# A change to a kernel

A Trainium2 kernel in raw Bass. Each change is traced through the code before it is run; then its result is given, and at the end why.

## The inputs

From the reference program:

~~~python
kernel_name = 'mk_vit_tower_d1_tok_img256_r4_616a53'
~~~

The reference program's inputs, by name, type and shape:

~~~text
x: float32 [32, 64, 64, 1]
L0_tok_p_w: float32 [32, 3]
L0_tok_p_b: float32 [32]
L0_tok_fw: float32 [4, 2, 32, 32, 12, 12, 2]
L0_tok_w1_w: float32 [4, 32, 32]
L0_tok_w1_b: float32 [4, 32]
L0_tok_w2_w: float32 [4, 32, 32]
L0_tok_w2_b: float32 [4, 32]
L0_tok_q1_w: float32 [4, 32]
L0_tok_q1_b: float32 [4]
L0_tok_q2_w: float32 [1, 4]
L0_tok_q2_b: float32 [1]
L0_attn_Wq: float32 [64, 512]
L0_attn_bq: float32 [512]
L0_attn_Wk: float32 [64, 512]
L0_attn_bk: float32 [512]
L0_attn_Wv: float32 [64, 512]
L0_attn_bv: float32 [512]
L0_attn_Wu: float32 [512, 64]
L0_attn_bu: float32 [64]
L0_ffn_Wq_pk: float32 [64, 512]
L0_ffn_pk_keys: float32 [2, 64, 8, 32]
L0_ffn_Wq: float32 [64, 512]
L0_ffn_keys_table: float32 [32768, 64]
L0_ffn_values_table: float32 [32768, 64]
L0_ffn_Wo: float32 [512, 64]
~~~

## The kernel

This version passes the check below. Parts that the changes do not touch are left out, as marked.

~~~python
from contextlib import ExitStack
import numpy as np
import concourse.bass as bass
from concourse import mybir
ALU = mybir.AluOpType
ACT = mybir.ActivationFunctionType
AX = mybir.AxisListType
F32 = mybir.dt.float32
U32 = mybir.dt.uint32
P = 128
B, S = 32, 64
C = 32
L = 4
M1 = 12
GB = 4
G = B // GB
HE = 8
K = 16
NK = 64
NKV = NK * NK
MID = 4
J = M1 * M1
XP = S // 2
BANK = 512
PAIRS = [(a, K // (a + 1)) for a in range(K)]
NC = sum(n for _, n in PAIRS)
RING = 4
PIECES = 2 * HE
FY, FX = 2 * 2 * M1, 3 * 2 * M1
PAD = 96
CODE = 64
CODE_AT = 7
ROUND = 2.0 ** 23
BIG = 1e30
LOWEST = -3e38
EPS = 1e-5
def shape_constants():
# ... lines 38 to 73 left out
    strict = np.tile(np.where(j >= i, -BIG, 0.0), (2, 1))
    causal = np.tile(np.where(j > i, -BIG, 0.0), (2, 1))
    rows = np.tile((np.arange(S) > 0) * 1.0, 2)[:, None]
# ... lines 77 to 79 left out
    code = np.tile(((np.arange(HE)[:, None] * float(NKV) + 1) * CODE + first[None] + CODE_AT).reshape(1, HE * K), (P, 1))
    first = np.tile(first * 1.0, (P, 1))
    iota = np.tile(np.arange(K) - float(CODE_AT), (P, 1))
# ... lines 83 to 89 left out
CONST_AT, CONST = shape_constants()
PE_STEPS = ["mid", "image", "h1", "x1", "x2", "qpk", "sims0", "sims1"]
ACT_STEPS = ["mid", "sd1", "x1", "sd2", "x2", "qpk", "sims0", "sims1"]
DVE_STEPS = ["image", "h1", "var1", "xn1", "h2", "var2", "xn2"]
ATT_PE = [["q0", "q1", "q2", "q3", "k0", "k1", "k2", "k3", "v0", "v1", "scores", "pT0", "pT1", "o", "y"],
          ["q0", "q1", "q2", "q3", "k0", "k1", "k2", "k3", "scores", "pT0", "pT1", "o", "y"]]
ATT_ACT = [["q0", "q1", "q2", "q3", "v0", "v1", "exp", "pT", "oT"], ["q0", "q1", "q2", "q3", "exp", "pT", "oT"]]
ATT_DVE = [["k0", "k1", "k2", "k3", "shifted", "prob", "pT", "oT"], ["k0", "k1", "k2", "k3", "shifted", "prob"]]
BANKS = [dict(q=(2, 3, 4, 5), k=(6, 7, 2, 3), v=(4, 5), scores=6, pT=6, o=0, y=5),
         dict(q=(4, 5, 6, 7), k=(2, 3, 4, 5), scores=0, pT=0, o=2, y=4)]
def wait_apart(eng, sem, value, turns):
    eng.wait_ge(sem, value)
    if not isinstance(value, int):
        eng.sem_inc(turns, 1)
def reached(eng, sem, steps, name, turn, apart_from=None):
    value = turn * len(steps) + steps.index(name) + 1
    if apart_from is None:
        eng.wait_ge(sem, value)
    else:
        wait_apart(eng, sem, value, apart_from)
def strided(t, start, dims, rows=(0, P)):
    pitch = 1
    for n in t.shape[1:]:
        pitch *= n
    return bass.AP(tensor=t, offset=start + rows[0] * pitch,
                   ap=[[pitch, rows[1] - rows[0]]] + [[a, b] for a, b in dims])
BY_ACT = [0, 1, 2, 3, 11, 12, 13, 14]
DVE_SEQ = 19
RANK_SEQ = 58
LAST_SEQ = 5
class Steps:
    def __init__(self, sem, per, turn):
        self.sem, self.per, self.turn, self.n = sem, per, turn, 0
    def add(self, ins):
        ins.then_inc(self.sem, 1)
        self.n += 1
    def so_far(self, eng):
        eng.wait_ge(self.sem, self.turn * self.per + self.n)
    def so_far_apart(self, eng, turns):
        wait_apart(eng, self.sem, self.turn * self.per + self.n, turns)
    def close(self):
        assert self.n == self.per, (self.sem, self.n)
def build(nc, x, const, w2s, w1s, fw, b1, b2, w2q, q1t, q2c, q2b, wq, wk, wv, wu, bu, wpk, pk, wq2, wo, table, out):
    ctx = ExitStack()
    with ctx:
        def sb(name, n, dt=F32):
            return ctx.enter_context(nc.sbuf_tensor(name, [P, n], dt))
        def sem(name):
            return ctx.enter_context(nc.semaphore(name))
        cst = sb("cst", CONST.shape[1])
        def const_of(name, rows=(0, P)):
            o, n = CONST_AT[name]
            return cst[rows[0]:rows[1], o:o + n]
        ident = const_of("ident")
        w2_all, w1_all = sb("w2_all", L * C), sb("w1_all", L * P)
        w2_now, w1_now, q_now = sb("w2_now", C), sb("w1_now", P), sb("q_now", C)
        q_all = sb("q_all", (L + 1) * C)
        fw_now = sb("fw_now", J * C)
        b1_all, b2_all = sb("b1_all", L * C), sb("b2_all", L * 16)
        q1_s, q2_s, q2b_s, q2blk = sb("q1_s", MID), sb("q2_s", 1), sb("q2b_s", 1), sb("q2blk", 16)
        wq_s, wk_s, wv_s, wpk_s, wq2_s = (sb(n, HE * S) for n in ("wq_s", "wk_s", "wv_s", "wpk_s", "wq2_s"))
        wu_s, wo_s, bu_s = sb("wu_s", 4 * S), sb("wo_s", 4 * S), sb("bu_s", S)
# ... lines 152 to 157 left out
        vk = sb("vk", 3 * 2 * J)
        modes = sb("modes", J * 16)
        mixed = sb("mixed", 576)
        mixT = sb("mixT", M1 * P)
        zx = sb("zx", 16 * P)
        zxT = sb("zxT", 16 * P)
        mid = sb("mid", 2 * BANK)
        hT = sb("hT", GB * S)
        h1, h2, h2p = sb("h1", 2 * S), sb("h2", 2 * S), sb("h2p", 2 * S)
        zero = sb("zero", C)
        stat, mv, rs, xn = sb("stat", 12), sb("mv", 4), sb("rs", 10), sb("xn", 2 * S)
        xT, xT2, xT2p = sb("xT", GB * S), sb("xT2", GB * S), sb("xT2p", GB * S)
        NQ = HE * GB * S
# ... lines 171 to 182 left out
        den = sb("den", 2 * HE)
        steps, posf, code, whole, base, behind, place, found, row = [
            sims2[:, HE * NC + i * HE * K:HE * NC + (i + 1) * HE * K] for i in (0, 1, 2, 3, 0, 2, 1, 3, 2)]
        idx = sb("idx", 2 * HE * K, U32)
        wts = sb("wts", 2 * HE * K)
        ring = sb("ring", RING * K * P)
        w2q_s = ring
        kv = sb("kv", 2 * HE * P)
        kvp = sb("kvp", HE * P)
        kv_of = [kvp[:, :], kv[:, HE * P:2 * HE * P]]
        res = sb("res", 2 * S)
        ps = ctx.enter_context(nc.psum_tensor("ps", [P, 8, BANK], F32))
        loaded, built, slots, gath = sem("loaded"), sem("built"), sem("slots_free"), [sem(f"gathered{i}") for i in range(RING)]
        memz = sem("zeroed")
        pe_turns, dve_turns, pool_turns = sem("pe_turns"), sem("dve_turns"), sem("pool_turns")
        qall_pe = sem("qall_pe")
        img_sem, img_done = sem("image_in"), sem("image_ready")
        fw_sem, staged = sem("fw_in"), sem("layer_weights")
        a_full, a_act = sem("ux_full"), sem("ux_act")
        t1_full, t1_act = sem("pix_full"), sem("pix_act")
        t2_full, t2_act = sem("uxT_full"), sem("uxT_act")
        v_full, v_act = sem("vk_full"), sem("vk_act")
        q_full = sem("mid_layer")
        c_full, c_done, c_seq = sem("modes_full"), sem("modes_done"), sem("modes_seq")
        m_full, m_act = sem("mixed_full"), sem("mixed_act")
        e_full, e_act, e_dve, e_seq = sem("mixT_full"), sem("mixT_act"), sem("mixT_dve"), sem("mixT_seq")
        f_full, f_act, f_dve = sem("zx_full"), sem("zx_act"), sem("zx_dve")
        t3_full, t3_act, t3_dve = sem("zxT_full"), sem("zxT_act"), sem("zxT_dve")
        r_full, r_act, r_dve = sem("relu_full"), sem("relu_act"), sem("relu_dve")
        l1_full, l1_act, l1_dve = sem("last_full"), sem("last_act"), sem("last_dve")
        pe_step, act_step, dve_step = sem("pe_step"), sem("act_step"), sem("dve_step")
        att = [dict(pe=sem(f"att{i}_pe"), act=sem(f"att{i}_act"), dve=sem(f"att{i}_dve")) for i in range(2)]
        piece_seq, idx_ready = sem("piece_seq"), sem("idx_ready")
        att_seq = [sem("att0_seq"), sem("att1_seq")]
        dve_seq, rank_seq = sem("dve_seq"), sem("rank_seq")
        top_ready, exp_done, weighed, scaled = sem("top_ready"), sem("exp_done"), sem("weighed"), sem("rows_scaled")
        saved, kv_saved, out_ready, stored = sem("tokens_saved"), sem("kv_saved"), sem("out_ready"), sem("stored")
        cleared = sem("images_cleared")
        N_LOADS = 18
        def ux_tile(t):
            return (strided(ux, t * 32, [(2, 16), (P, M1), (1, 2)]),
                    strided(ps, (2 + t) * BANK, [(2 * M1, 16), (2, M1), (1, 2)]))
        def vk_tile(t):
            return (strided(vk, t * 6, [(1, 6), (J, 6), (M1, M1)]),
                    strided(ps, (2 + t) * BANK, [(FX, 6), (M1, 6), (1, M1)]))
        def mixed_tile(t):
            return (strided(mixed, t * 24, [(4, 6), (48, 12), (1, 4)]),
                    strided(ps, (6 + t) * BANK, [(48, 6), (4, 12), (1, 4)]))
        def mixT_tile(k):
            r = (0, 4 * M1)
            return (strided(mixT, k * BANK, [(P, 4), (C, GB), (1, C)], r),
                    strided(ps, (2 + k) * BANK, [(C, 4), (P, GB), (1, C)], r))
        def zx_tile(k):
            return (strided(zx, k * 8, [(2, 4), (32, S), (1, 2)]),
                    strided(ps, (5 + k) * BANK, [(P, 4), (2, S), (1, 2)]))
        def pixT_tile(t):
            return (strided(pixT, (t // 2 * 8 + t % 2) * P, [(2 * P, 4), (1, P)]),
                    strided(ps, (6, 7, 2, 3, 4, 5, 6, 7)[t] * BANK, [(P, 4), (1, P)]))
        def oT_tile(i, b2):
            return (strided(oT[i], b2 * S, [(P, 2), (2 * P, 4), (1, S)]),
                    strided(ps, (BANKS[i]["o"] + b2) * BANK, [(4 * S, 2), (S, 4), (1, S)]))
        block = ctx.enter_context(nc.Block())
        @block.sync
        def _(sp):
            loads = [(cst[:, :], const), (w2_all[:, :], w2s), (b2_all[0:2 * C, :], b2), (w2q_s[0:C + 1, 0:(2 * L + 1) * P], w2q),
                     (q1_s[0:C + 1, :], q1t), (q2_s[:, :], q2c), (q2b_s[:, :], q2b), (b1_all[0:1, :], b1),
                     (wq_s[0:S + 1, :], wq), (wk_s[0:S + 1, :], wk), (wv_s[0:S + 1, :], wv), (wpk_s[0:S + 1, :], wpk),
                     (wq2_s[0:S + 1, :], wq2), (wu_s[:, :], wu), (wo_s[:, :], wo), (bu_s[:, :], bu), (pk_s[:, :], pk),
                     (w1_all[:, :], w1s)]
            assert len(loads) == N_LOADS
            sp.dma_start(img_in[:, :], x[0]).then_inc(img_sem, 16)
            for dst, src in loads:
                sp.dma_start(dst, src).then_inc(loaded, 16)
            def layer_weights(g):
                with sp.Fori(1, L) as l:
                    sp.wait_ge(m_full, (g * L + l) * 2)
                    sp.dma_start(fw_now[:, :], fw[bass.ds(l, 1)].rearrange("a p n -> (a p) n")).then_inc(fw_sem, 16)
            sp.dma_start(fw_now[:, :], fw[0]).then_inc(fw_sem, 16)
            with sp.Fori(1, G) as g:
                layer_weights(g - 1)
                sp.wait_ge(m_full, g * L * 2)
                sp.dma_start(fw_now[:, :], fw[0]).then_inc(fw_sem, 16)
                sp.wait_ge(img_done, g)
                sp.dma_start(img_in[:, :], x[bass.ds(g, 1)].rearrange("a p n -> (a p) n")).then_inc(img_sem, 16)
            layer_weights(G - 1)
        @block.tensor
        def _(pe):
            def mm(out_, lhsT, rhs, start=True, stop=True, **kw):
                return nc.tensor.matmul(out_, lhsT, rhs, start=start, stop=stop, **kw)
            def turned(out_, in_, rows=P):
                return nc.tensor.transpose(out_, in_, ident[0:rows, 0:rows])
            def pix_tile(c, bank, sem_):
                for i in range(4):
                    xp = 4 * c + i
                    last = turned(ps[:, bank, i * P:(i + 1) * P], pixT[:, xp * P:(xp + 1) * P])
                last.then_inc(sem_, 1)
            def mid_layer(weights, last):
                for c in range(8):
                    q = c % 4
                    ins = mm(ps[32 * q:32 * q + 32, c // 4, :], weights, pix[:, c * BANK:(c + 1) * BANK],
                             start=False, stop=last, skip_group_check=True)
                return ins
            def layer(n):
                for xp in range(XP):
                    t, i = divmod(xp, 8)
# ... lines 288 to 333 left out
                for kx in range(M1):
                    if kx % 6 == 0:
                        pe.wait_ge(c_done, n * 2 + kx // 6 + 1)
                    for ky in range(M1):
                        j, q = kx * M1 + ky, ky % 4
                        at = ((kx % 6) * 3 + ky // 4) * 16
                        ins = mm(ps[32 * q:32 * q + 32, 6 + kx // 6, at:at + 16], fw_now[:, j * C:(j + 1) * C],
                                 modes[:, j * 16:(j + 1) * 16], skip_group_check=True)
                    if kx % 6 == 5:
                        ins.then_inc(m_full, 1)
# ... lines 344 to 351 left out
                for ky in range(M1):
                    kyi, q = divmod(ky, 4)
                    ins = mm(ps[:, 5 + kyi, q * P:(q + 1) * P],
                             mixT[:, ky * P:(ky + 1) * P], const_of("iv"))
                    if q == 3:
                        ins.then_inc(f_full, 1)
# ... lines 358 to 375 left out
            def tokenizer(g):
                pe.wait_ge(img_done, g + 1)
                for c in range(8):
                    q = c % 4
                    mm(ps[32 * q:32 * q + 32, c // 4, 0:16], zero[:, 0:C], zero[:, 0:16], start=True, stop=False,
                       skip_group_check=True)
                with pe.Fori(0, L) as l:
                    layer(g * L + l)
            def queries(i, turn):
                X, W = ((xT, wq_s), (xT2p, wq2_s))[i]
                for t in range(4):
                    for h in (2 * t, 2 * t + 1):
                        ins = mm(ps[0:S, BANKS[i]["q"][t], (h % 2) * 256:(h % 2 + 1) * 256], W[0:S + 1, h * S:(h + 1) * S],
                                 X[0:S + 1, :])
                    ins.then_inc(att[i]["pe"], 1)
# ... lines 391 to 403 left out
            def values(turn):
                for t in range(2):
                    reached(pe, att[0]["act"], ATT_ACT[0], f"q{2 + t}", turn)
                    mm(ps[:, BANKS[0]["v"][t], :], xT[0:S + 1, t * P:(t + 1) * P], wv_s[0:S + 1, :]).then_inc(att[0]["pe"], 1)
            def scores(i, turn):
                reached(pe, att[i]["act"], ATT_ACT[i], "q3", turn)
                reached(pe, att[i]["dve"], ATT_DVE[i], "k3", turn, pe_turns)
                for hp in range(4):
                    for b in range(GB):
                        for h2 in range(2):
                            c = (2 * hp + h2) * GB * S + b * S
                            ins = mm(ps[S * h2:S * h2 + S, BANKS[i]["scores"] + hp // 2,
                                        (hp % 2) * 256 + b * S:(hp % 2) * 256 + (b + 1) * S],
                                     qT[i][:, c:c + S], kT[i][:, c:c + S], skip_group_check=True)
                ins.then_inc(att[i]["pe"], 1)
            def turned_probs(i, turn):
                reached(pe, att[i]["dve"], ATT_DVE[i], "prob", turn)
                for k in range(8):
                    ins = turned(ps[:, BANKS[i]["pT"] + k // 4, (k % 4) * P:(k % 4 + 1) * P],
                                 zxT[:, sc_at[i] + k * P:sc_at[i] + (k + 1) * P])
                    if k % 4 == 3:
                        ins.then_inc(att[i]["pe"], 1)
            def weighted(i, turn):
# ... lines 427 to 429 left out
                for hp in range(4):
                    for bp in range(2):
                        for h2 in range(2):
                            for b2 in range(2):
                                r = slice(S * b2, S * b2 + S)
                                h = 2 * hp + h2
                                v = vv[r, bp * 512 + h * S:bp * 512 + (h + 1) * S] if i == 0 else \
                                    kv_of[bp][r, h * P + S:(h + 1) * P]
                                ins = mm(ps[S * h2:S * h2 + S, BANKS[i]["o"] + b2, (bp * 4 + hp) * S:(bp * 4 + hp + 1) * S], v,
# ... lines 439 to 441 left out
            def result(i, turn):
                if i == 0:
                    reached(pe, att[i]["dve"], ATT_DVE[i], "oT", turn)
                reached(pe, att[i]["act"], ATT_ACT[i], "oT", turn)
                W = (wu_s, wo_s)[i]
                for bp in range(2):
                    for hp in range(4):
                        ins = mm(ps[:, BANKS[i]["y"], bp * S:(bp + 1) * S], oT[i][:, (hp * 2 + bp) * P:(hp * 2 + bp + 1) * P],
                                 W[:, hp * S:(hp + 1) * S], start=(hp == 0), stop=(hp == 3), skip_group_check=True)
                ins.then_inc(att[i]["pe"], 1)
            def features_down(g, name):
                reached(pe, dve_step, DVE_STEPS, name, g, pe_turns)
                for t in range(2):
                    ins = turned(ps[0:S, 6, t * P:(t + 1) * P], xn[:, t * S:(t + 1) * S])
                ins.then_inc(pe_step, 1)
            def group(g, g_last):
# ... lines 458 to 460 left out
                for c in range(8):
# ... lines 462 to 464 left out
                    pix_tile(c, (2, 3, 4, 5, 6, 7, 2, 3)[c], l1_full)
                if g_last is not None:
                    pe.wait_ge(l1_act, g * 4 + 3)
                    pe.wait_ge(l1_dve, g * 4 + 3)
# ... lines 469 to 471 left out
                pe.wait_ge(l1_dve, g * 4 + 4)
                mid_layer(q_all[:, L * C:(L + 1) * C], True).then_inc(pe_step, 1)
                if g_last is not None:
                    pe.wait_ge(kv_saved, g_last + 1)
                    wait_apart(pe, slots, RING + (g_last + 1) * PIECES, pe_turns)
                    keys(1, g_last)
                if g_last is not None:
                    reached(pe, att[1]["act"], ATT_ACT[1], "q2", g_last)
                reached(pe, act_step, ACT_STEPS, "mid", g)
                for i in range(8):
                    ins = mm(ps[:, 6, i * 16:(i + 1) * 16], mid[:, i * P:(i + 1) * P], q2blk[:, :])
                ins.then_inc(pe_step, 1)
                if g_last is not None:
                    scores(1, g_last)
                reached(pe, dve_step, DVE_STEPS, "image", g, pe_turns)
# ... lines 487 to 494 left out
                scores(0, g)
                if g_last is not None:
                    turned_probs(1, g_last)
                    weighted(1, g_last)
                turned_probs(0, g)
                weighted(0, g)
                result(0, g)
                if g_last is not None:
                    result(1, g_last)
                features_down(g, "xn2")
                reached(pe, act_step, ACT_STEPS, "x2", g)
                for c in range(4):
                    ins = mm(ps[:, 2 + c // 2, (c % 2) * 256:(c % 2 + 1) * 256], wpk_s[0:S + 1, c * P:(c + 1) * P], xT2[0:S + 1, :])
                ins.then_inc(pe_step, 1)
                if g_last is not None:
                    pe.wait_ge(out_ready, g_last + 1)
                reached(pe, act_step, ACT_STEPS, "qpk", g)
                for t in range(2):
                    for c in range(4):
                        ins = mm(ps[:, 4 + 2 * t + c // 2, (c % 2) * 256:(c % 2 + 1) * 256],
                                 qpk[:, c * 256 + t * P:c * 256 + (t + 1) * P], pk_s[:, c * 256:(c + 1) * 256])
                    ins.then_inc(pe_step, 1)
                reached(pe, act_step, ACT_STEPS, "sims0", g, pe_turns)
            pe.wait_ge(loaded, 16 * N_LOADS)
            for s in range(1, L + 1):
                mm(ps[:, 2, s * MID:(s + 1) * MID], w2q_s[0:C + 1, s * P:(s + 1) * P], q1_s[0:C + 1, :],
                   skip_group_check=True)
            for k, s in enumerate([0] + list(range(L + 1, 2 * L + 1))):
                ins = mm(ps[:, 2, 0:MID], w2q_s[0:C + 1, s * P:(s + 1) * P], q1_s[0:C + 1, :],
                         start=(k == 0), stop=(k == L), skip_group_check=True)
            ins.then_inc(qall_pe, 1)
            pe.wait_ge(built, 1)
            group(0, None)
            group(1, None)
            with pe.Fori(2, G) as g:
                group(g, g - 2)
            reached(pe, act_step, ACT_STEPS, "sims1", G - 1)
            for turn in (G - 2, G - 1):
                pe.wait_ge(saved, turn + 1)
                if turn == G - 1:
                    pe.wait_ge(out_ready, turn)
                queries(1, turn)
                pe.wait_ge(kv_saved, turn + 1)
                pe.wait_ge(slots, RING + (turn + 1) * PIECES)
                keys(1, turn)
# ... lines 540 to 544 left out
        def _(act):
            def copy(out_, in_, func=ACT.Copy, **kw):
                return nc.scalar.activation(out_, in_, func, **kw)
            def bank(b, n=BANK, rows=(0, P)):
                return ps[rows[0]:rows[1], b, 0:n]
            def layer(g, l, work):
                n = g * L + l
                copy(w2_now[:, :], w2_all[:, l * C:(l + 1) * C]).then_inc(staged, 1)
                copy(w1_now[:, :], w1_all[:, l * P:(l + 1) * P]).then_inc(staged, 1)
                copy(q_now[:, :], q_all[:, l * C:(l + 1) * C]).then_inc(staged, 1)
                def pix_tile(c):
                    act.wait_ge(t1_full, n * 8 + c + 1)
                    copy(pix[:, c * BANK:(c + 1) * BANK], bank((6, 7, 5, 6, 7, 4, 6, 7)[c])).then_inc(t1_act, 1)
                for t in range(4):
                    act.wait_ge(a_full, n * 4 + t + 1)
                    copy(*ux_tile(t)).then_inc(a_act, 1)
                pix_tile(0)
                for t in range(3):
                    act.wait_ge(t2_full, n * 3 + t + 1)
                    copy(uxT[:, t * BANK:(t + 1) * BANK], bank(2 + t)).then_inc(t2_act, 1)
                pix_tile(1)
                pix_tile(2)
                for t in range(2):
                    act.wait_ge(v_full, n * 2 + t + 1)
                    copy(*vk_tile(t)).then_inc(v_act, 1)
                for c in range(3, 8):
                    pix_tile(c)
                work()
                for t in range(2):
                    act.wait_ge(m_full, n * 2 + t + 1)
                    copy(*mixed_tile(t)).then_inc(m_act, 1)
                act.wait_ge(e_full, n * 3 + 2)
                copy(*mixT_tile(1)).then_inc(e_act, 1)
                for k in (0, 2):
                    act.wait_ge(f_full, n * 3 + k + 1)
                    copy(*zx_tile(k)).then_inc(f_act, 1)
                for t in (1, 3):
                    act.wait_ge(t3_full, n * 4 + t + 1)
                    copy(zxT[:, t * BANK:(t + 1) * BANK], bank(2 + t)).then_inc(t3_act, 1)
                for t in (0, 2, 4, 6):
                    act.wait_ge(r_full, n * 8 + t + 1)
                    copy(*pixT_tile(t), ACT.Relu).then_inc(r_act, 1)
            def weigh(turn, t):
                act.wait_ge(top_ready, turn * 2 + t + 1)
                nc.scalar.activation(top[:, :], top[:, :], ACT.Exp).then_inc(exp_done, 1)
            def clear_images():
                copy(pixT[:, :], strided(zero, 0, [(0, XP * P)]))
                copy(modes[:, :], strided(zero, 0, [(0, J * 16)])).then_inc(cleared, 1)
            def draw_grid(g):
                act.wait_ge(cleared, g + 1)
                for k in range(3):
                    copy(strided(pixT, k + 1, [(P, XP), (C, GB)]), strided(cst, CONST_AT["grid"][0] + k, [(3, XP), (0, GB)]))
            def tokenizer(g, g_rank, g_last):
                act.wait_ge(img_sem, 16 * g + 16)
                copy(strided(pixT, 0, [(C, XP * GB)]), img_in[:, :]).then_inc(img_done, 1)
                for l in range(L):
                    if l == 0 and g_last is not None:
                        save_keys(g_last)
                    if l % 2 and g_rank is not None:
                        weigh(g_rank, l // 2)
                    layer(g, l, lambda: weigh_rows((g_last, g_rank)[l // 2], BY_ACT[2 * l - 4:][:2]))
            def weigh_rows(turn, ks):
                if turn is None:
                    return
                for k in ks:
                    slot = k % RING
                    act.wait_ge(weighed, turn * 2 + k // HE + 1)
                    act.wait_ge(gath[slot], (turn * (PIECES // RING) + k // RING + 1) * K * 16)
                    for m in range(K):
                        rows = ring[:, (slot * K + m) * P:(slot * K + m + 1) * P]
                        ins = nc.scalar.activation(rows, rows, ACT.Copy, scale=wts[:, k * K + m:k * K + m + 1])
                    ins.then_inc(scaled, 1)
            def deviation(g, i):
                reached(act, dve_step, DVE_STEPS, f"var{i}", g)
                nc.scalar.activation(rs[:, 0:2], rs[:, 2:4], ACT.Sqrt).then_inc(act_step, 1)
                reached(act, pe_step, PE_STEPS, f"x{i}", g)
                copy((xT, xT2)[i - 1][0:S, :], bank(6, 256, (0, S))).then_inc(act_step, 1)
            def save_keys(turn):
                act.wait_ge(slots, RING + turn * PIECES + HE)
                copy(kvp[:, :], kv[:, 0:HE * P]).then_inc(kv_saved, 1)
            def queries(i, turn, ts=range(4)):
                for t in ts:
                    reached(act, att[i]["pe"], ATT_PE[i], f"q{t}", turn)
                    copy(qT[i][:, t * BANK:(t + 1) * BANK], bank(BANKS[i]["q"][t], BANK, (0, S)),
                         scale=float(S) ** -0.5).then_inc(att[i]["act"], 1)
            def values(turn):
                for t in range(2):
                    reached(act, att[0]["pe"], ATT_PE[0], f"v{t}", turn)
                    copy(vv[:, t * BANK:(t + 1) * BANK], bank(BANKS[0]["v"][t])).then_inc(att[0]["act"], 1)
            def exp(i, turn):
                reached(act, att[i]["dve"], ATT_DVE[i], "shifted", turn)
                s = zxT[:, sc_at[i]:sc_at[i] + 2 * BANK]
                nc.scalar.activation(s, s, ACT.Exp).then_inc(att[i]["act"], 1)
            def turned_probs(i, turn):
                if i == 0:
                    reached(act, att[i]["pe"], ATT_PE[i], "pT0", turn)
                    copy(pT[i][:, 0:BANK], bank(BANKS[i]["pT"])).then_inc(att[i]["act"], 1)
                else:
                    reached(act, att[i]["pe"], ATT_PE[i], "pT1", turn)
                    copy(pT[i][:, 0:2 * BANK], ps[:, BANKS[i]["pT"]:BANKS[i]["pT"] + 2, :].rearrange("p a b -> p (a b)")
                         ).then_inc(att[i]["act"], 1)
            def weighted(i, turn):
                reached(act, att[i]["pe"], ATT_PE[i], "o", turn)
                if i == 1:
                    copy(*oT_tile(i, 1))
                copy(*oT_tile(i, 0)).then_inc(att[i]["act"], 1)
            def group(g, g_rank, g_last):
                tokenizer(g, g_rank, g_last)
                for c in (0, 2, 4, 6):
                    act.wait_ge(l1_full, g * 8 + c + 1)
                    copy(pix[:, c * BANK:(c + 1) * BANK], bank((2, 3, 4, 5, 6, 7, 2, 3)[c])).then_inc(l1_act, 1)
                if g_last is not None:
                    queries(1, g_last, range(3))
                reached(act, pe_step, PE_STEPS, "mid", g)
                copy(mid[:, :], ps[:, 0:2, :].rearrange("p a b -> p (a b)"), ACT.Relu).then_inc(act_step, 1)
                if g_last is not None:
                    queries(1, g_last, [3])
                deviation(g, 1)
                if g_last is not None:
                    exp(1, g_last)
                queries(0, g)
                values(g)
                if g_last is not None:
                    turned_probs(1, g_last)
                exp(0, g)
                if g_last is not None:
                    weighted(1, g_last)
                turned_probs(0, g)
                clear_images()
                weighted(0, g)
                draw_grid(g + 1)
                deviation(g, 2)
                reached(act, pe_step, PE_STEPS, "qpk", g)
                copy(qpk[:, 0:2 * BANK], ps[:, 2:4, :].rearrange("p a b -> p (a b)")).then_inc(act_step, 1)
                for t in range(2):
                    reached(act, pe_step, PE_STEPS, f"sims{t}", g)
                    copy(sims[:, t * 2 * BANK:(t + 1) * 2 * BANK],
                         ps[:, 4 + 2 * t:6 + 2 * t, :].rearrange("p a b -> p (a b)")).then_inc(act_step, 1)
                if g_last is not None:
                    store(g_last)
            def store(turn):
                act.wait_ge(out_ready, turn + 1)
                act.dma_start(out[bass.ds(turn, 1)].rearrange("a t p n -> p (a t) n"),
                              res[:, :].rearrange("p (t n) -> p t n", t=2)).then_inc(stored, 16)
            act.wait_ge(built, 1)
            clear_images()
            draw_grid(0)
            group(0, None, None)
            group(1, 0, None)
            with act.Fori(2, G) as g:
                group(g, g - 1, g - 2)
            weigh(G - 1, 0)
            save_keys(G - 2)
            weigh_rows(G - 2, BY_ACT[4:])
            weigh(G - 1, 1)
            for turn in (G - 2, G - 1):
                queries(1, turn)
                exp(1, turn)
                turned_probs(1, turn)
                weighted(1, turn)
                store(turn)
                if turn == G - 2:
                    weigh_rows(G - 1, BY_ACT[:4])
                    save_keys(G - 1)
                    weigh_rows(G - 1, BY_ACT[4:])
            act.wait_ge(stored, 16 * G + 16)
        @block.vector
        def _(dve):
            v = nc.vector
            def bank(b, n=BANK, rows=(0, P)):
                return ps[rows[0]:rows[1], b, 0:n]
            def relu(out_, in_):
                return v.tensor_scalar(out_, in_, 0.0, None, ALU.max)
            def piece(k, turn):
                slot = k % RING
                if k in BY_ACT:
                    dve.wait_ge(scaled, turn * len(BY_ACT) + BY_ACT.index(k) + 1)
                else:
                    mine = [i for i in range(PIECES) if i not in BY_ACT]
                    dve.wait_ge(gath[slot], (turn * (PIECES // RING) + k // RING + 1) * K * 16)
                    rows = strided(ring, slot * K * P, [(P, K), (1, P)])
                    v.tensor_tensor(rows, rows, strided(wts, k * K, [(1, K), (0, P)]), ALU.mult).then_inc(piece_seq, 1)
                    dve.wait_ge(piece_seq, turn * len(mine) + mine.index(k) + 1)
                v.tensor_reduce(kv[:, k * P:(k + 1) * P], strided(ring, slot * K * P, [(1, P), (P, K)]), AX.X,
                                ALU.add).then_inc(slots, 1)
            def layer(g, l, work):
                n = g * L + l
                v.tensor_tensor(modes[0:2 * C, 0:16], modes[0:2 * C, 0:16], b2_all[0:2 * C, l * 16:(l + 1) * 16],
                                ALU.add).then_inc(c_seq, 1)
                work(0)
                dve.wait_ge(c_seq, n + 1)
                dve.wait_ge(c_full, n + 1)
                for part in range(2):
                    for h in range(2):
                        r = (64 * h, 64 * h + 64)
                        m = strided(modes, part * J // 2 * 16 + 2 * h, [(4, GB), (1, 2), (16, J // 2)], r)
                        ins = v.tensor_tensor(m, m, strided(ps, 2 * BANK + part * J // 2, [(BANK, GB), (J, 2), (1, J // 2)], r),
                                              ALU.add)
                    ins.then_inc(c_done, 1)
                work(1)
                dve.wait_ge(e_full, n * 3 + 1)
                v.tensor_copy(*mixT_tile(0)).then_inc(e_seq, 1)
                dve.wait_ge(e_seq, n + 1)
                m = strided(mixT, 0, [(C, GB), (1, C)], (0, 1))
                v.tensor_tensor(m, m, strided(b1_all, l * C, [(0, GB), (1, C)], (0, 1)), ALU.add).then_inc(e_dve, 1)
                dve.wait_ge(e_full, n * 3 + 3)
                v.tensor_copy(*mixT_tile(2)).then_inc(e_dve, 1)
                dve.wait_ge(f_full, n * 3 + 2)
                v.tensor_copy(*zx_tile(1)).then_inc(f_dve, 1)
                for t in (0, 2):
                    dve.wait_ge(t3_full, n * 4 + t + 1)
                    v.tensor_copy(zxT[:, t * BANK:(t + 1) * BANK], bank(2 + t)).then_inc(t3_dve, 1)
                for t in (1, 3, 5, 7):
                    dve.wait_ge(r_full, n * 8 + t + 1)
                    relu(*pixT_tile(t)).then_inc(r_dve, 1)
# ... lines 760 to 783 left out
            def keys(i, turn, ts=range(4)):
                for t in ts:
                    reached(dve, att[i]["pe"], ATT_PE[i], f"k{t}", turn)
                    v.tensor_copy(kT[i][:, t * BANK:(t + 1) * BANK], bank(BANKS[i]["k"][t], BANK, (0, S))
                                  ).then_inc(att[i]["dve"], 1)
            def masked(i, turn, seq):
                reached(dve, att[i]["pe"], ATT_PE[i], "scores", turn)
                rows = strided(zxT, sc_at[i], [(S, 16), (1, S)])
                o = CONST_AT[("strict", "causal")[i]][0]
                seq.add(v.tensor_tensor(rows, strided(ps, BANKS[i]["scores"] * BANK, [(S, 16), (1, S)]),
                                        strided(cst, o, [(0, 16), (1, S)]), ALU.add))
                seq.so_far(dve)
                seq.add(v.tensor_reduce(red[:, 48 * i:48 * i + 16], rows, AX.X, ALU.max))
                seq.so_far(dve)
                v.tensor_tensor(rows, rows, strided(red, 48 * i, [(1, 16), (0, S)]), ALU.subtract).then_inc(att[i]["dve"], 1)
            def probabilities(i, turn, seq):
                rows = strided(zxT, sc_at[i], [(S, 16), (1, S)])
                total, inverse = red[:, 48 * i + 16:48 * i + 32], red[:, 48 * i + 32:48 * i + 48]
                reached(dve, att[i]["act"], ATT_ACT[i], "exp", turn)
                seq.add(v.tensor_reduce(total, rows, AX.X, ALU.add))
                seq.so_far(dve)
                seq.add(v.reciprocal(inverse, total))
                seq.so_far(dve)
                if i == 0:
                    seq.add(v.tensor_scalar(inverse, inverse, const_of("rows")[:, 0:1], None, ALU.mult))
                    seq.so_far(dve)
                v.tensor_tensor(rows, rows, strided(red, 48 * i + 32, [(1, 16), (0, S)]), ALU.mult).then_inc(att[i]["dve"], 1)
            def rank(t, g, seq):
# ... lines 812 to 884 left out
                hot3 = strided(oneh, 0, [(K * K, HE), (K, K), (1, K)])
                per_pair = lambda i: strided(sims2, HE * NC + i * HE * K, [(1, HE * K), (0, K)])
                seq.so_far(dve)
                seq.add(v.tensor_tensor(hot, per_pair(1), strided(cst, CONST_AT["first"][0], [(0, HE * K), (1, K)]), ALU.is_ge))
# ... lines 889 to 923 left out
            def group(g, g_rank, g_last):
                seq = Steps(dve_seq, DVE_SEQ, g)
                rseq = Steps(rank_seq, RANK_SEQ, g_rank)
                seq0, seq1 = Steps(att_seq[0], 5, g), Steps(att_seq[1], LAST_SEQ, g_last)
                ranking = [rank(t, g_rank, rseq) if g_rank is not None else None for t in range(2)]
                def ranks(t, count):
                    for _ in range(count):
                        if ranking[t]:
                            next(ranking[t], None)
                def pieces(turn, ks):
                    if turn is not None:
                        for k in ks:
                            if k == 0 and g_last is not None:
                                dve.wait_ge(kv_saved, g_last + 1)
                            piece(k, turn)
                plan = [(lambda: ranks(0, 4), lambda: (ranks(0, 2), pieces(g_last, [11, 12]))),
                        (lambda: ranks(0, 4), lambda: (ranks(0, 2), pieces(g_last, [13, 14, 15]))),
                        (lambda: ranks(1, 4), lambda: (ranks(1, 2), pieces(g_rank, [0, 1]))),
                        (lambda: ranks(1, 4), lambda: (ranks(1, 2), pieces(g_rank, [2, 3, 4])))]
                dve.wait_ge(img_done, g + 1)
                for l in range(L):
                    layer(g, l, lambda i: plan[l][i]())
                if g_rank is not None:
                    rseq.close()
                for c in (1, 3, 5, 7):
                    dve.wait_ge(l1_full, g * 8 + c + 1)
                    v.tensor_copy(pix[:, c * BANK:(c + 1) * BANK], bank((2, 3, 4, 5, 6, 7, 2, 3)[c])).then_inc(l1_dve, 1)
                if g_last is not None:
                    keys(1, g_last)
                reached(dve, pe_step, PE_STEPS, "image", g)
                for x2 in range(2):
                    for ci in range(2):
                        r = (x2 * S, x2 * S + S)
                        ins = v.tensor_scalar(strided(hT, 32 * ci + x2, [(2, 4), (8, 4), (S, GB)], (0, S)),
                                              strided(ps, 6 * BANK + ci * S, [(16, 4), (4, 4), (1, GB)], r),
                                              q2b_s[r[0]:r[1], 0:1], None, ALU.add)
                ins.then_inc(dve_step, 1)
                turn_over(g_rank, g_last, seq1)
                reached(dve, pe_step, PE_STEPS, "h1", g)
                v.tensor_copy(h1[:, :], bank(7, 2 * S)).then_inc(dve_step, 1)
                reached(dve, dve_step, DVE_STEPS, "h1", g)
                normalise(h1, 1, g, seq)
                pieces(g_rank, [5])
                if g_last is not None:
                    masked(1, g_last, seq1)
                keys(0, g, range(2))
                if g_last is not None:
                    probabilities(1, g_last, seq1)
                keys(0, g, range(2, 4))
                pieces(g_rank, [6])
                masked(0, g, seq0)
                probabilities(0, g, seq0)
                reached(dve, att[0]["pe"], ATT_PE[0], "pT1", g)
                v.tensor_copy(pT[0][:, BANK:2 * BANK], bank(BANKS[0]["pT"] + 1)).then_inc(att[0]["dve"], 1)
                pieces(g_rank, [7])
                reached(dve, att[0]["pe"], ATT_PE[0], "o", g)
                v.tensor_copy(*oT_tile(0, 1)).then_inc(att[0]["dve"], 1)
# ... lines 981 to 986 left out
                normalise(h2, 2, g, seq)
                if g_last is not None:
                    finish(g_last, seq1)
                pieces(g_rank, [8, 9, 10])
                seq.close()
            def turn_over(g_rank, g_last, seq):
                if g_last is not None:
                    dve.wait_ge(stored, 16 * g_last + 16)
                    seq.add(v.tensor_copy(res[:, :], h2p[:, :]))
                    seq.so_far(dve)
                if g_rank is not None:
                    reached(dve, dve_step, DVE_STEPS, "h2", g_rank)
                    v.tensor_copy(h2p[:, :], h2[:, :])
                    if g_last is not None:
                        reached(dve, att[1]["pe"], ATT_PE[1], "q3", g_last)
                    v.tensor_copy(xT2p[0:S + 1, :], xT2[0:S + 1, :]).then_inc(saved, 1)
            def finish(turn, seq):
                reached(dve, att[1]["pe"], ATT_PE[1], "y", turn)
                v.tensor_tensor(res[:, :], res[:, :], bank(BANKS[1]["y"], 2 * S), ALU.add).then_inc(out_ready, 1)
                seq.close()
            for z in (zero, modes, zx, mixT, q_all):
                v.memset(z[:, :], 0.0)
            for o in (xT, xT2):
                ins = v.memset(o[S:S + 1, :], 1.0)
            ins.then_inc(memz, 1)
            dve.wait_ge(memz, 1)
            v.memset(res[:, :], 0.0).then_inc(stored, 16)
            v.memset(red[:, :], 0.0).then_inc(slots, RING)
            v.memset(top[:, :], 0.0).then_inc(r_act, 4)
            v.memset(den[:, :], 0.0).then_inc(r_dve, 4)
            dve.wait_ge(loaded, 16 * N_LOADS)
            v.tensor_scalar(b1_all[0:1, :], b1_all[0:1, :], float(S), None, ALU.mult)
            v.tensor_scalar(b2_all[0:2 * C, :], b2_all[0:2 * C, :], float(S), None, ALU.mult)
            v.tensor_scalar(q2blk[:, :], const_of("q2m"), q2_s[:, 0:1], None, ALU.mult)
            dve.wait_ge(qall_pe, 1)
            for s in range(L + 1):
                ins = v.tensor_tensor(strided(q_all, s * C, [(MID, GB), (1, MID)]), strided(ps, 2 * BANK + s * MID, [(0, GB), (1, MID)]),
                                      const_of("img").rearrange("p (b m) -> p b m", m=MID), ALU.mult)
            ins.then_inc(built, 1)
            group(0, None, None)
            group(1, 0, None)
            with dve.Fori(2, G) as g:
                group(g, g - 1, g - 2)
            rseq = Steps(rank_seq, RANK_SEQ, G - 1)
            for _ in rank(0, G - 1, rseq):
                pass
            for k in range(11, PIECES):
                piece(k, G - 2)
            for _ in rank(1, G - 1, rseq):
                pass
            rseq.close()
            for turn in (G - 2, G - 1):
# ... lines 1039 to 1043 left out
                keys(1, turn)
                turn_over(turn + 1 if turn < G - 1 else None, turn, seq1)
                masked(1, turn, seq1)
                probabilities(1, turn, seq1)
                finish(turn, seq1)
        @block.gpsimd
        def _(pool):
            with pool.Fori(0, G) as g:
                for k in range(PIECES):
                    if k % HE == 0:
                        pool.wait_ge(idx_ready, g * 2 + k // HE + 1)
                    wait_apart(pool, slots, g * PIECES + k + 1, pool_turns)
                    for m in range(K):
                        o = (k % RING * K + m) * P
                        pool.indirect_dma_start(out=ring[:, o:o + P], out_offset=None, in_=table,
                                                in_offset=bass.IndirectOffsetOnAxis(ap=idx[:, k * K + m:k * K + m + 1], axis=0)
                                                ).then_inc(gath[k % RING], 16)
def kernel(**inputs):
# ... lines 1062 to 1066 left out
    f = _np.float32
    z = lambda *s: _np.zeros(s, f)
    laid = {}
    laid["x"] = a["x"].reshape(G, GB, XP, 2, S).transpose(0, 3, 4, 2, 1).reshape(G, P, XP * GB)
# ... lines 1071 to 1074 left out
    laid["w2s"] = _np.tile(w2s.reshape(C, L * C), (4, 1))
# ... lines 1076 to 1079 left out
    laid["fw"] = a["tok_fw"].transpose(0, 1, 6, 2, 4, 5, 3).reshape(L, P, J * C)
    laid["b1"] = a["tok_w1_b"].reshape(1, L * C)
    b2 = z(2, C, L, GB, 2, 2)
    b2[0, :, 1:, :, 0, 0] = a["tok_w2_b"][:L - 1].T[:, :, None]
# ... lines 1084 to 1091 left out
    laid["w2q"] = w2q.reshape(C + 1, (2 * L + 1) * P)
    laid["q1t"] = _np.concatenate([a["tok_q1_w"].T, a["tok_q1_b"][None]])
    q2 = z(4, 32)
    q2[:, :GB * MID] = _np.tile(a["tok_q2_w"].reshape(1, MID), (4, GB))
    laid["q2c"] = q2.reshape(P, 1)
    laid["q2b"] = _np.tile(a["tok_q2_b"].reshape(1, 1), (P, 1))
    for n, w, b in (("wq", "attn_Wq", "attn_bq"), ("wk", "attn_Wk", "attn_bk"), ("wv", "attn_Wv", "attn_bv")):
        laid[n] = _np.concatenate([a[w], a[b][None]])
    laid["wu"] = a["attn_Wu"].reshape(4, P, S).transpose(1, 0, 2).reshape(P, 4 * S)
    laid["bu"] = _np.tile(a["attn_bu"][None], (P, 1))
# ... lines 1102 to 1112 left out
    for name, v in laid.items():
        v = _np.ascontiguousarray(v)
        arrays[f"in_{name}"] = v
        args[name] = nc.dram_tensor(f"in_{name}", v.shape, _mybir.dt.from_np(v.dtype), kind="ExternalInput").ap()
    args["out"] = nc.dram_tensor("out_h", (G, 2, P, S), F32, kind="ExternalOutput").ap()
    build(nc, **args)
    r = _run(nc, [arrays], core_ids=[0])
    return r.results[0]["out_h"].reshape(B, S, S)
~~~

## The check

Each version is built for the chip and then run in the instruction-level simulator with its race detector on. The run must end, and the outputs must be finite and agree with the reference within bounds. A version can fail by a data race, a semaphore race, a deadlock, NaN or inf, wrong values, a read of memory that it has not written, or a refusal by the build. The simulator fills memory that was never written with NaN and refuses most reads of bytes that still belong to an earlier tile. The race detector takes semaphore waits and drains, with what follows from them, as order. Queue order serves between TensorE's matmuls and transposes, except in the row-tile case below; on another engine it does not order a compute instruction's write after an earlier compute instruction's read, whatever the distance. It also counts as data races, when nothing orders them, two engines on one PSUM bank and 32-partition quadrant, reads included; two matmuls from different row tiles of one tiling mode into one bank and quadrant; and two Pool instructions in which different Q7 cores both read or both write the same 16 partitions, the cores being counted from each operand's start partition. A wait on an engine's compute instruction covers its earlier compute instructions. Most reads of SBUF or PSUM bytes last written under another tensor's name are refused, padding included.

## Change 1, to the kernel above

~~~diff
--- before.py
+++ after.py
@@ -192,6 +192,7 @@
         kv_of = [kvp[:, :], kv[:, HE * P:2 * HE * P]]
         res = sb("res", 2 * S)
         ps = ctx.enter_context(nc.psum_tensor("ps", [P, 8, BANK], F32))
+        cst_in = sem("constants_in")
         loaded, built, slots, gath = sem("loaded"), sem("built"), sem("slots_free"), [sem(f"gathered{i}") for i in range(RING)]
         memz = sem("zeroed")
         pe_turns, dve_turns, pool_turns = sem("pe_turns"), sem("dve_turns"), sem("pool_turns")
@@ -218,7 +219,7 @@
         top_ready, exp_done, weighed, scaled = sem("top_ready"), sem("exp_done"), sem("weighed"), sem("rows_scaled")
         saved, kv_saved, out_ready, stored = sem("tokens_saved"), sem("kv_saved"), sem("out_ready"), sem("stored")
         cleared = sem("images_cleared")
-        N_LOADS = 18
+        N_LOADS, N_EARLY = 17, 6
         def ux_tile(t):
             return (strided(ux, t * 32, [(2, 16), (P, M1), (1, 2)]),
                     strided(ps, (2 + t) * BANK, [(2 * M1, 16), (2, M1), (1, 2)]))
@@ -245,14 +246,14 @@
         @block.sync
         def _(sp):
             loads = [(cst[:, :], const), (w2_all[:, :], w2s), (b2_all[0:2 * C, :], b2), (w2q_s[0:C + 1, 0:(2 * L + 1) * P], w2q),
-                     (q1_s[0:C + 1, :], q1t), (q2_s[:, :], q2c), (q2b_s[:, :], q2b), (b1_all[0:1, :], b1),
+                     (q1_s[0:C + 1, :], q1t), (q2_s[:, :], q2c), (b1_all[0:1, :], b1), (q2b_s[:, :], q2b),
                      (wq_s[0:S + 1, :], wq), (wk_s[0:S + 1, :], wk), (wv_s[0:S + 1, :], wv), (wpk_s[0:S + 1, :], wpk),
                      (wq2_s[0:S + 1, :], wq2), (wu_s[:, :], wu), (wo_s[:, :], wo), (bu_s[:, :], bu), (pk_s[:, :], pk),
                      (w1_all[:, :], w1s)]
-            assert len(loads) == N_LOADS
+            assert len(loads) == N_LOADS + 1
             sp.dma_start(img_in[:, :], x[0]).then_inc(img_sem, 16)
             for dst, src in loads:
-                sp.dma_start(dst, src).then_inc(loaded, 16)
+                sp.dma_start(dst, src).then_inc(cst_in if dst is loads[0][0] else loaded, 16)
             def layer_weights(g):
                 with sp.Fori(1, L) as l:
                     sp.wait_ge(m_full, (g * L + l) * 2)
@@ -515,7 +516,7 @@
                                  qpk[:, c * 256 + t * P:c * 256 + (t + 1) * P], pk_s[:, c * 256:(c + 1) * 256])
                     ins.then_inc(pe_step, 1)
                 reached(pe, act_step, ACT_STEPS, "sims0", g, pe_turns)
-            pe.wait_ge(loaded, 16 * N_LOADS)
+            pe.wait_ge(loaded, 16 * N_EARLY)
             for s in range(1, L + 1):
                 mm(ps[:, 2, s * MID:(s + 1) * MID], w2q_s[0:C + 1, s * P:(s + 1) * P], q1_s[0:C + 1, :],
                    skip_group_check=True)
@@ -524,6 +525,7 @@
                          start=(k == 0), stop=(k == L), skip_group_check=True)
             ins.then_inc(qall_pe, 1)
             pe.wait_ge(built, 1)
+            pe.wait_ge(loaded, 16 * N_LOADS)
             group(0, None)
             group(1, None)
             with pe.Fori(2, G) as g:
@@ -585,6 +587,8 @@
                     act.wait_ge(r_full, n * 8 + t + 1)
                     copy(*pixT_tile(t), ACT.Relu).then_inc(r_act, 1)
             def weigh(turn, t):
+                if turn is None:
+                    return
                 act.wait_ge(top_ready, turn * 2 + t + 1)
                 nc.scalar.activation(top[:, :], top[:, :], ACT.Exp).then_inc(exp_done, 1)
             def clear_images():
@@ -597,12 +601,17 @@
             def tokenizer(g, g_rank, g_last):
                 act.wait_ge(img_sem, 16 * g + 16)
                 copy(strided(pixT, 0, [(C, XP * GB)]), img_in[:, :]).then_inc(img_done, 1)
+                if g_last is None:
+                    work = [lambda: weigh(g_rank, 0), lambda: weigh_rows(g_rank, [0, 1]),
+                            lambda: (weigh_rows(g_rank, [2]), weigh(g_rank, 1)), lambda: weigh_rows(g_rank, [3])]
+                else:
+                    save_keys(g_last)
+                    work = [lambda: weigh_rows(g_last, [11, 12]),
+                            lambda: (weigh(g_rank, 0), weigh_rows(g_last, [13, 14])),
+                            lambda: weigh_rows(g_rank, [0, 1]),
+                            lambda: (weigh(g_rank, 1), weigh_rows(g_rank, [2, 3]))]
                 for l in range(L):
-                    if l == 0 and g_last is not None:
-                        save_keys(g_last)
-                    if l % 2 and g_rank is not None:
-                        weigh(g_rank, l // 2)
-                    layer(g, l, lambda: weigh_rows((g_last, g_rank)[l // 2], BY_ACT[2 * l - 4:][:2]))
+                    layer(g, l, work[l])
             def weigh_rows(turn, ks):
                 if turn is None:
                     return
@@ -686,9 +695,11 @@
                 act.wait_ge(out_ready, turn + 1)
                 act.dma_start(out[bass.ds(turn, 1)].rearrange("a t p n -> p (a t) n"),
                               res[:, :].rearrange("p (t n) -> p t n", t=2)).then_inc(stored, 16)
+            act.wait_ge(memz, 1)
+            clear_images()
+            act.wait_ge(cst_in, 16)
+            draw_grid(0)
             act.wait_ge(built, 1)
-            clear_images()
-            draw_grid(0)
             group(0, None, None)
             group(1, 0, None)
             with act.Fori(2, G) as g:
@@ -936,10 +947,16 @@
                             if k == 0 and g_last is not None:
                                 dve.wait_ge(kv_saved, g_last + 1)
                             piece(k, turn)
-                plan = [(lambda: ranks(0, 4), lambda: (ranks(0, 2), pieces(g_last, [11, 12]))),
-                        (lambda: ranks(0, 4), lambda: (ranks(0, 2), pieces(g_last, [13, 14, 15]))),
-                        (lambda: ranks(1, 4), lambda: (ranks(1, 2), pieces(g_rank, [0, 1]))),
-                        (lambda: ranks(1, 4), lambda: (ranks(1, 2), pieces(g_rank, [2, 3, 4])))]
+                if g_last is None:
+                    plan = [(lambda: ranks(0, 12), lambda: ranks(1, 2)),
+                            (lambda: ranks(1, 4), lambda: pieces(g_rank, [0, 1])),
+                            (lambda: ranks(1, 4), lambda: (ranks(1, 4), pieces(g_rank, [2]))),
+                            (lambda: None, lambda: pieces(g_rank, [3, 4]))]
+                else:
+                    plan = [(lambda: ranks(0, 4), lambda: (ranks(0, 2), pieces(g_last, [11, 12]))),
+                            (lambda: ranks(0, 4), lambda: (ranks(0, 2), pieces(g_last, [13, 14, 15]))),
+                            (lambda: ranks(1, 4), lambda: (ranks(1, 2), pieces(g_rank, [0, 1]))),
+                            (lambda: ranks(1, 4), lambda: (ranks(1, 2), pieces(g_rank, [2, 3, 4])))]
                 dve.wait_ge(img_done, g + 1)
                 for l in range(L):
                     layer(g, l, lambda i: plan[l][i]())
@@ -1004,17 +1021,19 @@
                 reached(dve, att[1]["pe"], ATT_PE[1], "y", turn)
                 v.tensor_tensor(res[:, :], res[:, :], bank(BANKS[1]["y"], 2 * S), ALU.add).then_inc(out_ready, 1)
                 seq.close()
-            for z in (zero, modes, zx, mixT, q_all):
+            v.memset(zero[:, :], 0.0).then_inc(memz, 1)
+            for z in (q_all, zx, mixT):
                 v.memset(z[:, :], 0.0)
             for o in (xT, xT2):
                 ins = v.memset(o[S:S + 1, :], 1.0)
             ins.then_inc(memz, 1)
-            dve.wait_ge(memz, 1)
+            dve.wait_ge(memz, 2)
             v.memset(res[:, :], 0.0).then_inc(stored, 16)
             v.memset(red[:, :], 0.0).then_inc(slots, RING)
             v.memset(top[:, :], 0.0).then_inc(r_act, 4)
             v.memset(den[:, :], 0.0).then_inc(r_dve, 4)
-            dve.wait_ge(loaded, 16 * N_LOADS)
+            dve.wait_ge(cst_in, 16)
+            dve.wait_ge(loaded, 16 * N_EARLY)
             v.tensor_scalar(b1_all[0:1, :], b1_all[0:1, :], float(S), None, ALU.mult)
             v.tensor_scalar(b2_all[0:2 * C, :], b2_all[0:2 * C, :], float(S), None, ALU.mult)
             v.tensor_scalar(q2blk[:, :], const_of("q2m"), q2_s[:, 0:1], None, ALU.mult)
~~~

### Trace

1. The hunks in order:
 - A new semaphore `cst_in`.
 - `N_LOADS, N_EARLY = 17, 6` replaces 18.
 - In the `loads` list, `b1_all` and `q2b_s` swap places. The first load now increments `cst_in`, the rest `loaded`.
 - PE waits `16 * N_EARLY` before the `q_all` products in bank 2, then `16 * N_LOADS` after `built`.
 - ACT: `weigh` accepts None. `tokenizer` picks its side work from a `work` list that depends on `g_last`.
 - ACT start: `memz` 1, `clear_images()`, `cst_in`, `draw_grid(0)`, then `built`.
 - DVE: a second `plan` for `g_last is None`.
 - DVE start: `zero` is memset first with its own `memz` increment, and `modes` is dropped from the memsets. Then come `memz` 2, `cst_in` 16 and `loaded` 96.

2. Load list. It has 18 entries and the assertion wants `N_LOADS + 1` = 18, so it holds. `dst is loads[0][0]` compares against the very tuple element, so only `cst` goes to `cst_in`. The next six are `w2_all`, `b2_all`, `w2q_s`, `q1_s`, `q2_s` and `b1_all`. PE's set-up reads `w2q_s` and `q1_s`; DVE's reads `b1_all`, `b2_all`, `q2_s` and `cst`. As a set, the early six hold what the set-up reads, apart from `cst`, which has its own semaphore. `loaded` ends at 17 * 16 = 272.

3. Does `loaded >= 96` mean that those six have landed? The sync engine runs `for dst, src in loads: sp.dma_start(dst, src).then_inc(...)` with no wait between, so all 17 loads can be in flight on one semaphore when PE executes `pe.wait_ge(loaded, 16 * N_EARLY)`. The Trainium skill's page on DMA bandwidth and descriptors says that a DMA's engines finish independently, that completion is not FIFO per issuing engine, and that two DMAs in flight sharing a semaphore can fill each other's count. The loads also differ in shape: `b1_all[0:1, :]` is one partition, and `w2q_s` has 33 partitions of (2L+1)*128 = 1152 floats. On the hardware queue, the sequencer writes the remaining 16 - k at once for a load on k engines.

4. Numbers for that: 96 can be met by partial counts of `wq_s`, `wk_s` and `b1_all` while `w2q_s` lacks an engine. The set of increments that satisfies the wait is therefore not fixed. Before the change every wait on `loaded` asked for 288, the whole total, which only all 18 completions could reach. Now two waits, PE's and DVE's, ask for 96 of a possible 272, with eleven later increments unordered against them. This is a wait that different increments can meet. The reads of `w2q_s` by `mm(ps[:, 2, ...])` and of `b1_all` by `tensor_scalar` rest on it.

5. Does any other wait cover the late loads for ACT? ACT waits `memz` 1, `cst_in` 16, `cleared` 1 (its own), `built` 1, then `img_sem` 16. `built` comes from DVE, which saw `loaded` at 96 and `qall_pe`, itself behind PE's wait of 96. PE's wait of 272 stands after `built` and sends ACT nothing before `layer(0, 0)`. The second copy there is `copy(w1_now[:, :], w1_all[:, l * P:(l + 1) * P])`, and `w1_all` is the eighteenth load. Nothing orders its DMA before this read, so a data race, or a read of unwritten bytes, stands here as well. It comes later in the program than the waits of step 4.

6. The other late loads: `q2b_s` is read by DVE after `reached(dve, pe_step, PE_STEPS, "image", g)`, and PE got there only after waiting 272, so it is covered. `wq_s`, `wk_s`, `wv_s`, `wu_s`, `wo_s`, `wpk_s`, `wq2_s` and `pk_s` are read by PE behind 272 where printed. The read of `bu_s` is in left-out lines.

7. Start-up clears. ACT reads `zero` after `memz` 1. Can another increment meet that 1? Both increments are DVE's, in its in-order queue, and the first belongs to the `zero` memset. DVE's `memz` 2 covers `q_all`, `zx`, `mixT` and the ones rows. `modes` is now written only by `clear_images`, whose copy raises `cleared`. DVE's first use in `layer` is after `img_done` 1, an ACT instruction later than that copy, so it is ordered. `draw_grid(0)` waits `cleared` 1 and then reads `cst` after `cst_in`. PE's first use of `zero` is behind `built`. These close.

8. ACT work when `g_last` is None and `g_rank` = 0: `weigh(0, 0)` in layer 0, rows [0, 1] in layer 1, row [2] and `weigh(0, 1)` in layer 2, row [3] in layer 3. DVE runs ranks(0, 12) and ranks(1, 2) in layer 0, four of rank 1 plus pieces 0 and 1 in layer 1, four and four plus piece 2 in layer 2, and pieces 3 and 4 in layer 3. Rank 1 gets 2 + 4 + 4 + 4 = 14 calls against 12 in the old plan. `next(..., None)` tolerates extras. Where the yields and the `exp_done` waits sit is left out, so interleaving inside `rank` is undecided. For group 0 every helper returns on None.

9. ACT work in the steady groups: `save_keys`, rows 11 and 12, then `weigh(g_rank, 0)` with 13 and 14, then 0 and 1, then `weigh(g_rank, 1)` with 2 and 3. The `scaled` order remains 11, 12, 13, 14, 0, 1, 2, 3, as `BY_ACT.index` needs. The `weigh` for half 0 now sits in layer 1 after the mixing copies. DVE's layer 1 `work(0)` may need `exp_done`, but the exp no longer precedes that layer's ACT copies. `rank` is partly left out, so whether a cycle forms cannot be settled from print. It would in any case arise after the start-up code.

10. Weighing. The start-up faults do not depend on any left-out line. The first met is the partial wait on `loaded`: 96 out of 272 with all seventeen loads outstanding, reached by PE and DVE before any product. The unordered ACT read of `w1_all` follows it and would be a data race on its own. A possible stall in the moved `weigh` ranks last. The forecast is a semaphore race, with a data race the nearest alternative.

Verdict before the run: it fails with a semaphore race (chance of passing: 3 in 100).

### Result

The version failed with a semaphore race.

~~~text
SemaphoreRace: PE (I-132) waits for semaphore $101 loaded >= 96, which can be met by SP (I-54) (incremented it to 16), SP (I-55) (incremented it to 32), SP (I-56) (incremented it to 48), SP (I-57) (incremented it to 64), SP (I-58) (incremented it to 80), SP (I-59) (incremented it to 96) and also by SP (I-59) (incremented it to 96), SP (I-60) (incremented it to 112), SP (I-61) (incremented it to 128), SP (I-62) (incremented it to 144), SP (I-63) (incremented it to 160), SP (I-64) (incremented it to 176): on hardware the wait may pass after either.
~~~

## Trying a fix

Steps 3 and 4 found this: PE's `loaded >= 96` counts I-54 to I-59, but I-59 to I-64 can meet it too. DVE's equal wait shares the fault. Step 5's unordered ACT read of `w1_all` also needs a wait for the late loads.

~~~diff
--- before.py
+++ after.py
@@ -193,5 +193,5 @@
         res = sb("res", 2 * S)
         ps = ctx.enter_context(nc.psum_tensor("ps", [P, 8, BANK], F32))
-        cst_in = sem("constants_in")
+        cst_in, early_in = sem("constants_in"), sem("early_in")
         loaded, built, slots, gath = sem("loaded"), sem("built"), sem("slots_free"), [sem(f"gathered{i}") for i in range(RING)]
         memz = sem("zeroed")
@@ -220,5 +220,5 @@
         saved, kv_saved, out_ready, stored = sem("tokens_saved"), sem("kv_saved"), sem("out_ready"), sem("stored")
         cleared = sem("images_cleared")
-        N_LOADS, N_EARLY = 17, 6
+        N_LOADS, N_EARLY = 11, 6
         def ux_tile(t):
             return (strided(ux, t * 32, [(2, 16), (P, M1), (1, 2)]),
@@ -251,8 +251,8 @@
                      (wq2_s[0:S + 1, :], wq2), (wu_s[:, :], wu), (wo_s[:, :], wo), (bu_s[:, :], bu), (pk_s[:, :], pk),
                      (w1_all[:, :], w1s)]
-            assert len(loads) == N_LOADS + 1
+            assert len(loads) == 1 + N_EARLY + N_LOADS
             sp.dma_start(img_in[:, :], x[0]).then_inc(img_sem, 16)
-            for dst, src in loads:
-                sp.dma_start(dst, src).then_inc(cst_in if dst is loads[0][0] else loaded, 16)
+            for i, (dst, src) in enumerate(loads):
+                sp.dma_start(dst, src).then_inc(cst_in if i == 0 else early_in if i <= N_EARLY else loaded, 16)
             def layer_weights(g):
                 with sp.Fori(1, L) as l:
@@ -517,5 +517,5 @@
                     ins.then_inc(pe_step, 1)
                 reached(pe, act_step, ACT_STEPS, "sims0", g, pe_turns)
-            pe.wait_ge(loaded, 16 * N_EARLY)
+            pe.wait_ge(early_in, 16 * N_EARLY)
             for s in range(1, L + 1):
                 mm(ps[:, 2, s * MID:(s + 1) * MID], w2q_s[0:C + 1, s * P:(s + 1) * P], q1_s[0:C + 1, :],
@@ -701,4 +701,5 @@
             draw_grid(0)
             act.wait_ge(built, 1)
+            act.wait_ge(loaded, 16 * N_LOADS)
             group(0, None, None)
             group(1, 0, None)
@@ -1034,5 +1035,5 @@
             v.memset(den[:, :], 0.0).then_inc(r_dve, 4)
             dve.wait_ge(cst_in, 16)
-            dve.wait_ge(loaded, 16 * N_EARLY)
+            dve.wait_ge(early_in, 16 * N_EARLY)
             v.tensor_scalar(b1_all[0:1, :], b1_all[0:1, :], float(S), None, ALU.mult)
             v.tensor_scalar(b2_all[0:2 * C, :], b2_all[0:2 * C, :], float(S), None, ALU.mult)
~~~

Six early loads alone raise `early_in` to 96, and eleven late ones raise `loaded` to 176, so every wait asks for a full total. ACT's new wait orders `w1_all` before its copy, and nothing that those loads need waits on ACT. One semaphore more is used. The remaining risk is the moved `weigh` calls against `exp_done` waits, which are likely in the left-out `rank` lines; the printed order shows no cycle. Chance of passing: 83 in 100.

The patched version passed the check.

The run confirms that the waits for the full totals pass the simulator's check; the patched version was not run on a chip. The patch cures the fault and keeps the split start-up. No run tested the ACT wait alone. That wait holds ACT's first group for all eleven late loads, although its unordered read in print was of `w1_all`. The forecast's worry about `rank` rested, as it said, on left-out lines.

## Why change 1 failed

The Trainium skill's page on DMA bandwidth and descriptors gives the rule: engines finish independently, completion is not FIFO per issuing engine, and loads sharing a semaphore can fill each other's count. Where the counted increments are those of loads, an increment outside the count is safe only when ordered after the wait or after the counted increments; the late loads were neither. Before the change each printed wait on `loaded` asked for 288, the sum of all eighteen. A chip could run the set-up products on stale `w2q_s` (not run).

The trace in hindsight. Steps 3 and 4 decided it. Recounted: 6 * 16 = 96, 17 * 16 = 272, 18 * 16 = 288, 2 + 4 + 4 + 4 = 14, all right. Step 9 has a false statement: it puts the moved `weigh` after the mixing copies, but in ACT's `layer` the call `work()` stands after the `pix_tile` copies and before the `mixed_tile` copies. Step 7's "written only by `clear_images`" holds for the start-up clear alone, since DVE's `layer` also writes `modes`. Neither bears on the verdict. Step 5's second fault, ACT's read of `w1_all` with no wait on its load, follows from the printed lines but no run shows it; in the patched version ACT waits for `loaded` at 176. Steps 8 and 9 left `rank` open because its lines are left out. The patched version keeps both the new DVE `plan` and ACT's moved `weigh` calls, so the doubts about a stall there are settled for the simulator.

To carry over. When a change lowers a DMA wait to part of what several in-flight loads add to one semaphore, check that the wait equals the full sum of the loads able to reach it; if not, give the subset its own semaphore, or order the other loads' increments after the wait or after the increments that it counts. Check also that every engine reading a late load still has a wait covering it.
